# A change to a kernel

A Trainium2 kernel in raw Bass. Each change is traced through the code before it is run; then its result is given, and at the end why.

## The inputs

From the reference program:

~~~python
kernel_name = 'mk_prb_d2_jaxref_r4_91a37f'
~~~

The reference program's inputs, by name, type and shape:

~~~text
L0_attn_x: float32 [1, 4096, 256]
L0_attn_Wq: float32 [1024, 256]
L0_attn_Wk: float32 [1024, 256]
L0_attn_Wv: float32 [1024, 256]
L0_attn_Wo: float32 [256, 1024]
L0_attn_Wg: float32 [16, 256]
L0_attn_Wb: float32 [16, 256]
L0_attn_cq_w: float32 [1024, 1, 4]
L0_attn_cq_b: float32 [1024]
L0_attn_ck_w: float32 [1024, 1, 4]
L0_attn_ck_b: float32 [1024]
L0_attn_cv_w: float32 [1024, 1, 4]
L0_attn_cv_b: float32 [1024]
L0_ffn_router_w: float32 [16, 256]
L0_ffn_router_bias: float32 [16]
L0_ffn_up_proj: float32 [16, 256, 128]
L0_ffn_gate_proj: float32 [16, 256, 128]
L0_ffn_down_proj: float32 [16, 128, 256]
L0_ffn_sh_gate: float32 [256, 256]
L0_ffn_sh_up: float32 [256, 256]
L0_ffn_sh_down: float32 [256, 256]
L1_attn_Wq: float32 [256, 256]
L1_attn_bq: float32 [256]
L1_attn_Wk: float32 [256, 256]
L1_attn_bk: float32 [256]
L1_attn_Wv: float32 [256, 256]
L1_attn_bv: float32 [256]
L1_attn_Wo: float32 [256, 256]
L1_attn_bo: float32 [256]
L1_ffn_router_prob: float32 [4, 512, 4]
L1_ffn_norm_w: float32 [256]
L1_ffn_norm_b: float32 [256]
L1_ffn_q_w: float32 [256, 256]
L1_ffn_q_b: float32 [256]
L1_ffn_k_w: float32 [256, 256]
L1_ffn_k_b: float32 [256]
L1_ffn_v_w: float32 [256, 256]
L1_ffn_v_b: float32 [256]
L1_ffn_o_w: float32 [256, 256]
L1_ffn_o_b: float32 [256]
~~~

## The kernel

This version passes the check below. Parts that the changes do not touch are left out, as marked.

~~~python
from contextlib import ExitStack
import numpy as np
import concourse.bass as bass
from concourse import mybir
F32 = mybir.dt.float32
F16 = mybir.dt.float16
U32 = mybir.dt.uint32
ALU = mybir.AluOpType
ACT = mybir.ActivationFunctionType
AX = mybir.AxisListType
P = 128
T = 4096
D = 256
KC = D // P
NT = T // P
BLK = 512
NB = T // BLK
H0, KD = 16, 64
NPAIR = H0 * KD // P
C = 64
# ... lines 21 to 30 left out
HF = 8
# ... lines 32 to 36 left out
CONST_COLS = {}
def shape_constants():
    p = np.arange(P)
    half, s = p // C, p % C
# ... lines 41 to 49 left out
        doublings.append(((s[:, None] // (2 * w) == t[None, :] // (2 * w)) * (s[:, None] % (2 * w) >= w) * (t[None, :] % (2 * w) < w) + (s[:, None] == t[None, :])) * -1.0)
    couples = (s[:, None] // 2 == t[None, :] // 2) * (s[:, None] % 2 < 1) * (t[None, :] % 2 >= 1) * 1.0
    eye_c = (s[:, None] == t[None, :]).astype(float)
# ... lines 53 to 59 stand in the diff
    keep = np.zeros((P, KC, EX))
    for e in range(EX):
        for c in range(KC):
# ... lines 63 to 73 left out
    at = 0
# ... lines 75 to 82 left out
def spread(ap, shape):
    return ap.to_broadcast(shape)
def looped(nc, eng, count):
    return nc.Fori(0, count, engines=[eng.engine], hint_back_edge=True)
def wait_apart(eng, g, *waits):
    values = [eng.to_reg(value) for _, value in waits]
    eng.wait_ge(g.const_in, 16)
    for (sem, _), value in zip(waits, values):
        eng.wait_ge(sem, value)
def wait_each(eng, *waits):
    for sem, value in waits:
        eng.wait_ge(sem, value)
def phase_norm_router(nc, g, ctx):
    def sb(name, shape, dt=F32):
        return ctx.enter_context(nc.sbuf_tensor(name, shape, dt))
    def ps(name, shape):
        return ctx.enter_context(nc.psum_tensor(name, shape, F32))
    sems = []
    def sem(name):
        sems.append(ctx.enter_context(nc.semaphore(name)))
        return sems[-1]
# ... lines 104 to 124 left out
    both = sb("both", [P, NT, NE])
# ... lines 126 to 159 left out
        sem(s) for s in ("tile_sum_d", "tile_sum_s", "sum_before_d", "n_tok_d", "n_tok_s", "above_d", "n_tile_d", "n_tile_b_d"))
    last_tile_d, last_tile_s, done_by_d, owner_d, owner_s, slot_mm, picked_d, slot_d, slot_s = (
        sem(s) for s in ("last_tile_d", "last_tile_s", "done_by_d", "owner_d", "owner_s", "slot_mm", "picked_d", "slot_d", "slot_s"))
    tail_v, tail_a = sem("tail_v"), sem("tail_a")
    cum_d, rows_d, sums_out = sem("cum_d"), sem("rows_d"), sem("sums_out")
# ... lines 165 to 167 left out
    def _(sp):
# ... lines 169 to 177 left out
        wide = CONST_COLS["slots_before"][0]
# ... lines 179 to 305 left out
        po = nc.gpsimd
# ... lines 307 to 353 left out
        te = nc.tensor
# ... lines 355 to 402 left out
def phase_projections(nc, g, ctx):
    def sb(name, shape, dt=F32):
        return ctx.enter_context(nc.sbuf_tensor(name, shape, dt))
    sems = []
    def sem(name):
        sems.append(ctx.enter_context(nc.semaphore(name)))
        return sems[-1]
# ... lines 410 to 414 left out
    HB = T // HALVES
# ... lines 416 to 431 left out
    conv_in, scaled, cleared, zero_d, tiny_d, slots_out = sem("conv_in"), sem("scaled"), sem("cleared"), sem("zero"), sem("tiny"), sem("slots_out")
# ... lines 433 to 444 left out
    def _(sp):
# ... lines 446 to 466 left out
    def _(pe):
        te = nc.tensor
# ... lines 469 to 488 left out
    def _(act):
# ... lines 490 to 530 left out
    def _(dve):
# ... lines 532 to 537 left out
        def taps(j, n, p, h):
            dve.wait_ge(raw_d, j * NB + (h + 1) * (NB // HALVES))
            rows = conv_of(n, p)[:, h * HB:(h + 1) * HB]
# ... lines 541 to 558 left out
    def _(pool):
        po = nc.gpsimd
        po.memset(zero[:], 0.0).then_inc(zero_d, 1)
        po.memset(tiny[:], 1e-30).then_inc(tiny_d, 1)
        po.memset(raw[:, :, 0:HALO], 0.0).then_inc(cleared, 1)
# ... lines 564 to 571 stand in the diff
        return sems[-1]
    def sem2(name):
        return [sem(f"{name}{x}") for x in range(2)]
    W = [P, NPAIR, C]
# ... lines 576 to 624 stand in the diff
            self.now, self.last, self.before = c + 1, c, c - 1
            self.level = [c * NL + n for n in range(NL + 1)]
            self.chunk = [c * 2 + x for x in range(2)]
            self.begun = [c * 2 + x for x in range(2)]
# ... lines 629 to 636 left out
    def couples(one):
# ... lines 638 to 641 left out
    def _(sp):
        def load_sums(dst, n, swapped, done):
            for x in range(2):
                for h in range(2):
                    half = 1 - h if swapped else h
                    sp.dma_start(dst[half * C:(half + 1) * C, x].rearrange("p n t -> p (n t)"),
                                 spread(g.sums_d[bass.ds(n.chunk[x], 1), h, :], [C, NPAIR * C])).then_inc(done[n.odd], 16)
        def load(name, dst, n):
            src = g.couples_d[name][bass.ds(n.c, 1)].rearrange("a p n t -> p (a n) t")
            return sp.dma_start(dst[:, n.odd].rearrange("p n x t -> p n (x t)"), src)
        def one(post, pre, ahead):
# ... lines 653 to 657 left out
            load_sums(sums, ahead, False, sums_in)
            if ahead.c > 1:
                for x in range(2):
# ... lines 661 to 666 stand in the diff
                for x in range(2):
# ... lines 668 to 691 stand in the diff
                return lambda p, hs: buffer[hs, p, :]
            return lambda p, hs: buffer[hs, r, p, :]
        def of_couple(buffer, r):
            return lambda p, hs: buffer[hs, r // 2, p, r % 2, :]
        def of_const(name):
# ... lines 697 to 748 stand in the diff
                pe.wait_ge(up_d[x], n.level[0])
            else:
                pe.wait_ge(up_d[x], n.level[k - 1])
# ... lines 752 to 770 stand in the diff
            if x == 0:
                pe.wait_ge(tok_d, n.last)
# ... lines 773 to 779 stand in the diff
        def new_outputs(n, x):
            return lambda p, h: product(p, h, p_o, OTHER, of(u), of(qk, n.ring[x]), start=False, stop=p == NPAIR - 1, shared=True)
# ... lines 782 to 791 stand in the diff
            out = p_u[:].rearrange("p n t -> p (n t)")
            if pairs[0] == 0:
# ... lines 794 to 801 stand in the diff
            last = [None] * len(products)
            for p in range(NPAIR):
                for h in range(2):
                    for i, one_product in enumerate(products):
# ... lines 806 to 965 stand in the diff
                act.wait_ge(lowc_d[x], n.level[k + 1])
            a.activation(inv_half[x][:] if k == NL - 1 else inv[x][:], p_low[x][:], ACT.Copy).then_inc(up_d[x], 1)
        def keep_last_inverse(n, x):
# ... lines 969 to 1005 stand in the diff
                             p_u[:].rearrange("p n t -> p (n t)")[:, 0:D], ACT.Copy).then_inc(tok_d, 1)
            if pre is not None:
                for x in range(2):
                    keep_last_inverse(pre, x)
        couples(one)
    @block.vector
    def _(dve):
        v = nc.vector
# ... lines 1014 to 1037 stand in the diff
            dve.wait_ge(w_d, n.ended[x])
            v.tensor_tensor(u[:], p_u[:], per_pair(g.beta, n.chunk[x]), ALU.mult).then_inc(u_d, 1)
# ... lines 1040 to 1046 stand in the diff
            dve.wait_ge(half_d[x], n.level[k])
            v.tensor_tensor(step[x][:], p_pre[x][:], over_pairs(masks[:, k - 1, :]), ALU.mult).then_inc(step_d[x], 1)
        def turn_first(n, x):
            dve.wait_ge(half_d[x], n.level[0])
            dve.wait_ge(inv1_d[x], n.now)
            v.transpose(inv_low[x][:], inv[x][:]).then_inc(lowc_d[x], 1)
        def turn_low(n, x, k):
# ... lines 1054 to 1063 stand in the diff
                turn_low(pre, 0, 1)
                turn_low(pre, 1, 1)
            if post is not None:
                take_state(post, 0)
            if pre is not None:
# ... lines 1069 to 1102 stand in the diff
    def _(pool):
# ... lines 1104 to 1109 stand in the diff
            if n.c > 1:
                pool.wait_ge(att_d[x], n.before)
                pool.wait_ge(relb_d[x], n.before)
                pool.wait_ge(rows_d[x], n.before)
            pool.wait_ge(sums_in[n.odd], n.filled * SUM_LOADS)
            po.tensor_tensor(gaps, sums[:, x], per_pair(g.cum, n.chunk[x]), ALU.subtract).then_inc(diff_d[x], 1)
# ... lines 1116 to 1150 stand in the diff
            po.tensor_copy(place[:, n.odd, :], g.slot[:, bass.ds(n.c, 1), :].rearrange("p a k -> p (a k)")).then_inc(place_d, 1)
            wait_each(pool, (place_d, n.now), (rows_in[n.odd], n.filled))
            for k in range(TOPK):
                po.indirect_dma_start(g.slots_d[:, :], bass.IndirectOffsetOnAxis(ap=place[:, n.odd, k:k + 1], axis=0),
                                      rows[:, n.odd, :], None).then_inc(scattered[n.odd], 16)
        def one(post, pre, ahead):
            if post is not None:
                decay_state(post, 0)
# ... lines 1159 to 1182 stand in the diff
        return ctx.enter_context(nc.sbuf_tensor(name, shape, dt))
    sems = []
    def sem(name):
        sems.append(ctx.enter_context(nc.semaphore("e_" + name)))
        return sems[-1]
    RING = 8
    LEAD = RING - 2
    SUB = BLK // P
# ... lines 1191 to 1200 left out
    banks = [ctx.enter_context(nc.psum_tensor(f"e_bank{n}", [P, BLK], F32)) for n in range(8)]
# ... lines 1202 to 1208 left out
        sem(n) for n in ("xt", "xtc", "gu", "tanh", "silu", "glu", "ht", "htc", "dn", "y"))
# ... lines 1210 to 1215 left out
    def _(sp):
        def load(j):
            if j >= RING:
                sp.wait_ge(xt_d, j - RING + 1)
            sp.dma_start(x_tile[:, j % RING, :], g.slots_d[j * P:(j + 1) * P, :]).then_inc(x_in[j % RING], 16)
# ... lines 1221 to 1238 left out
    def _(pe):
        te = nc.tensor
# ... lines 1241 to 1302 left out
    def _(act):
# ... lines 1304 to 1366 left out
def phase_second_norm(nc, g, ctx):
    def sb(name, shape, dt=F32):
        return ctx.enter_context(nc.sbuf_tensor(name, shape, dt))
    def ps(name):
        return ctx.enter_context(nc.psum_tensor(name, [P, 512], F32))
    sems = []
    def sem(name):
        sems.append(ctx.enter_context(nc.semaphore("s_" + name)))
        return sems[-1]
# ... lines 1376 to 1410 left out
        ps(n) for n in ("ps_xn", "ps_z", "ps_kv", "ps_q", "ps_qk", "ps_v", "ps_sum"))
    w_in, ready, pad_out = sem("w_in"), sem("ready"), sem("pad_out")
    cleared = sem("cleared")
    x_d = [sem(f"x_in{r}") for r in range(2)]
    routed_in = [sem(f"routed_in{r}") for r in range(2)]
    half_d, routed_d, x1_d, st1_d, mv1_d, ve1_d, rs1_d, xn1_d, st2_d, mv2_d, ve2_d, rs2_d, z_d = (
        sem(n) for n in ("half", "routed", "x1", "st1", "mv1", "ve1", "rs1", "xn1", "st2", "mv2", "ve2", "rs2", "z"))
    xnt_d, xns_d, zt_d, zs_d, kv_d, q_d, qk_d, v_d = (sem(n) for n in ("xnt", "xns", "zt", "zs", "kv", "q", "qk", "v"))
    kpre_d, vone_d, kmin_d, kexp_d, kf_d, sum_d, acc_d, qmin_d, qmax_d, qexp_d, qf_d = (
        sem(n) for n in ("kpre", "vone", "kmin", "kexp", "kf", "sum", "acc", "qmin", "qmax", "qexp", "qf"))
# ... lines 1421 to 1446 left out
        rows = "(c p) n -> p c n"
# ... lines 1448 to 1455 left out
        def load(n):
            sp.wait_ge(half_d, n.free)
            sp.dma_start(x_in[:, n.r, :], g.given["x"][bass.ds(n.t * P, P), :]).then_inc(x_d[n.r], 16)
# ... lines 1459 to 1479 left out
        po = nc.gpsimd
# ... lines 1481 to 1525 left out
        te = nc.tensor
# ... lines 1527 to 1688 left out
        def values(n):
            t = n.t
            dve.wait_ge(v_d, t + 1)
            v.tensor_tensor(g.v_one[:, bass.ds(t, 1), :, 0:3:2, :].rearrange("p a n h d -> p (a n) h d"),
                            p_v[:, 0:D].rearrange("p (n h d) -> p n h d", h=2, d=DF), v_b[:].rearrange("p (n h d) -> p n h d", h=2, d=DF),
                            ALU.add).then_inc(vout_d, 1)
# ... lines 1695 to 1716 left out
def phase_attention(nc, g, ctx):
    def sb(name, shape, dt=F32):
        return ctx.enter_context(nc.sbuf_tensor(name, shape, dt))
    sems = []
    def sem(name):
        sems.append(ctx.enter_context(nc.semaphore("a_" + name)))
        return sems[-1]
    HP = HF // 2
    NKT = T // P
    KB = T // BLK
    SUB = BLK // P
# ... lines 1728 to 1743 left out
    keys = sb("keys", [P, HF, T], F16)
# ... lines 1745 to 1769 left out
    p_o = ctx.enter_context(nc.psum_tensor("p_o", [P, BLK], F32))
    p_f = ctx.enter_context(nc.psum_tensor("p_f", [P, BLK], F32))
    w_in, cleared, ready = sem("w_in"), sem("cleared"), sem("ready")
    keys_in = [sem(f"keys_in{n}") for n in range(HP)]
    q_in = [sem(f"q_in{n}") for n in range(HP)]
    s_d, exp_d, pv_d, mm_d, red_d, max_d, neg_d, row_d, rowc_d = (
        sem(n) for n in ("s", "exp", "pv", "mm", "red", "max", "neg", "row", "rowc"))
    o_d, num_d, inv_d, attn_d = sem("o"), sem("num"), sem("inv"), sem("attn")
    lq_in, base_in, dens_d, dene_d, denr_d, nums_d, lin_d, fin_d, bb_d, out_d, out_out = (
        sem(n) for n in ("lq_in", "base_in", "dens", "dene", "denr", "nums", "lin", "fin", "bb", "out", "out_out"))
# ... lines 1780 to 1833 left out
        po = nc.gpsimd
# ... lines 1835 to 1876 left out
        te = nc.tensor
# ... lines 1878 to 2076 left out
        last = NB * HP - 1
# ... lines 2078 to 2083 left out
    runs = []
# ... lines 2085 to 2105 left out
        def sb(name, shape, dt=F32):
            return whole.enter_context(nc.sbuf_tensor(name, shape, dt))
# ... lines 2108 to 2112 left out
        g.beta = sb("beta", [P, NCH, NPAIR])
# ... lines 2114 to 2120 left out
        rows = "(c p) n -> p c n"
# ... lines 2122 to 2189 left out
~~~

## The check

Each version is built for the chip and then run in the instruction-level simulator with its race detector on. The run must end, and the outputs must be finite and agree with the reference within bounds. A version can fail by a data race, a semaphore race, a deadlock, NaN or inf, wrong values, a read of memory that it has not written, or a refusal by the build. The simulator fills memory that was never written with NaN and refuses most reads of bytes that still belong to an earlier tile.

## Change 1, to the kernel above

~~~diff
--- before.py
+++ after.py
@@ -53,7 +53,6 @@
     parts = {
         "eye": eye, "same_head": same_head, "running": running, "future": future,
         "couples": -couples - eye_c, "doublings": np.concatenate(doublings[1:], 1), "eye_c": eye_c,
-        "less_eye": -eye_c,
         "iota": np.tile(np.arange(NE), (P, 1)).astype(float),
         "head_block": (p[:, None] // DL == p[None, :] // DL).astype(float),
     }
@@ -564,8 +563,8 @@
 def phase_delta(nc, g, ctx):
     def sb(name, shape, dt=F32):
         return ctx.enter_context(nc.sbuf_tensor(name, shape, dt))
-    def ps(name):
-        return ctx.enter_context(nc.psum_tensor(name, [P, NPAIR, C], F32))
+    def ps(name, banks=1):
+        return ctx.enter_context(nc.psum_tensor(name, [P, NPAIR, banks * C], F32))
     sems = []
     def sem(name):
         sems.append(ctx.enter_context(nc.semaphore("d_" + name)))
@@ -576,49 +575,64 @@
     NL = LEVELS - 1
     SUM_LOADS = 4
     LAST = NCH // 2 - 1
-    k_t, q_t, v_t = (sb(n, [P, 2, NPAIR, 2, C]) for n in ("k_t", "q_t", "v_t"))
+    kq_t = sb("kq_t", [P, 2, 2, NPAIR, 2, C])
+    k_t, q_t = kq_t[:, 0], kq_t[:, 1]
+    v_t = sb("v_t", [P, 2, NPAIR, 2, C])
     sums = sb("sums", [P, 2, NPAIR, C])
     sums_k = sb("sums_k", [P, 2, NPAIR, C])
     wo = sb("wo", [P, NPAIR, D])
-    grow = sb("grow", [P, 4, NPAIR, C + 1])
+    grow = sb("grow", [P, 2, NPAIR, C + 1])
     rel = sb("rel", [P, 4, NPAIR, C + 1])
-    upper = sb("upper", [P, 4, NPAIR, C])
-    k_g = sb("k_g", [P, 2, NPAIR, C])
+    upper = [sb(f"upper{x}", W) for x in range(2)]
+    upper_wide = sb("upper_wide", [P, 2, NPAIR, 2 * C])
+    k_g, q_g = (sb(n, [P, 2, NPAIR, C]) for n in ("k_g", "q_g"))
+    v_turned = sb("v_turned", W)
+    v_row = sb("v_row", [P, 2, NPAIR, C])
     qk = sb("qk", [P, 4, NPAIR, C])
     inv = [sb(f"inv{x}", W) for x in range(2)]
     inv_half = [sb(f"inv_half{x}", W) for x in range(2)]
     inv_low = [sb(f"inv_low{x}", W) for x in range(2)]
     step = [sb(f"step{x}", W) for x in range(2)]
-    inv_fin = [sb(f"inv_fin{x}", W) for x in range(2)]
+    inv_fin = [sb(f"inv_fin{x}", [P, NPAIR, 2 * C]) for x in range(2)]
     k_row = sb("k_row", [P, 2, NPAIR, C])
     resid = sb("resid", W)
     u = sb("u", W)
     state = sb("state", W)
     state_dec = sb("state_dec", W)
-    o_t = sb("o_t", [P, 2, NPAIR, C])
+    o_t = sb("o_t", [P, NPAIR, 2, C])
     rows = sb("rows", [P, 2, D])
     place = sb("place", [P, 2, TOPK], U32)
     p_pre = [ps(f"pd_pre{x}") for x in range(2)]
     p_low = [ps(f"pd_low{x}") for x in range(2)]
-    p_r, p_o, p_u, p_n = ps("pd_r"), ps("pd_o"), ps("pd_u"), ps("pd_n")
+    p_o, p_u, p_kq = ps("pd_o"), ps("pd_u"), ps("pd_kq", 2)
+    p_r, p_n = (p_kq[:, b * NPAIR // 2:(b + 1) * NPAIR // 2, :].rearrange("p n (a t) -> p (n a) t", t=C) for b in range(2))
     sums_in, sums_k_in, k_in, q_in, v_in = ([sem(f"{n}_in{r}") for r in range(2)] for n in ("sums", "sums_k", "k", "q", "v"))
     rows_in = [sem(f"rows_in{r}") for r in range(2)]
     scattered = [sem(f"scattered{r}") for r in range(2)]
     place_d = sem("place")
     wo_in, cleared = sem("wo_in"), sem("cleared")
-    val_d, res_d, ress_d, w_d, u_d, o_d, ocp_d = (sem(s) for s in ("val", "res", "ress", "w", "u", "o", "ocp"))
+    res_d, ress_d, w_d, u_d, o_d, ocp_d = (sem(s) for s in ("res", "ress", "w", "u", "o", "ocp"))
     new_d, sdec_d, state_d = (sem(s) for s in ("new", "sdec", "state"))
     proj_d, tok_d = sem("proj"), sem("tok")
     diff_d, min_d, grow_d, rel_d, relb_d, qg_d, kg_d = (sem2(s) for s in ("diff", "min", "grow", "rel", "relb", "qg", "kg"))
-    kk_d, qk_d, kr_d, rows_d, upper_d, minus_d, att_d, inv1_d = (
-        sem2(s) for s in ("kk", "qk", "kr", "rows", "upper", "minus", "att", "inv1"))
+    kq_d, kr_d, rows_d, upper_d, minus_d, wide_d, att_d, inv1_d, vt_d, val_d = (
+        sem2(s) for s in ("kq", "kr", "rows", "upper", "minus", "wide", "att", "inv1", "vt", "val"))
     half_d, step_d, lowc_d, upmm_d, up_d = (sem2(s) for s in ("half", "step", "lowc", "upmm", "up"))
     g.used_sems = sems
     def per_pair(t, c):
         return spread(t[:, bass.ds(c, 1), :].rearrange("p a n -> p (a n)").unsqueeze(2), W)
     def over_pairs(ap):
         return spread(ap.unsqueeze(1), W)
+    B32 = C // 2
     SAME, OTHER = range(2)
+    def blocks_of(h):
+        to = (1 - h) * C
+        for a in range(2):
+            for b in range(2):
+                yield (slice(h * C + b * B32, h * C + (b + 1) * B32), slice(a * B32, (a + 1) * B32),
+                       slice(to + a * B32, to + (a + 1) * B32), slice(b * B32, (b + 1) * B32))
+    def half_of(h):
+        return slice(h * C, (h + 1) * C)
     class Couple:
         def __init__(self, c):
             self.c, self.odd = c, c % 2
@@ -661,6 +675,11 @@
                     sp.wait_ge(kr_d[x], ahead.before)
                     sp.wait_ge(kg_d[x], ahead.before)
             load("k", k_t, ahead).then_inc(k_in[ahead.odd], 16)
+            if ahead.c > 1:
+                for x in range(2):
+                    sp.wait_ge(kq_d[x], ahead.before)
+                    sp.wait_ge(qg_d[x], ahead.before)
+            load("q", q_t, ahead).then_inc(q_in[ahead.odd], 16)
             if ahead.c == 0:
                 sp.dma_start(wo[:], g.given["wo_t"].rearrange("(n p) d -> p n d", p=P)).then_inc(wo_in, 16)
             if ahead.c > 0:
@@ -668,24 +687,20 @@
                     sp.wait_ge(grow_d[x], ahead.last)
             load_sums(sums_k, ahead, True, sums_k_in)
             if ahead.c > 1:
-                sp.wait_ge(val_d, ahead.ended[1] - 4)
+                for x in range(2):
+                    sp.wait_ge(vt_d[x], ahead.before)
             load("v", v_t, ahead).then_inc(v_in[ahead.odd], 16)
             if ahead.c > 1:
                 sp.wait_ge(scattered[ahead.odd], ahead.emptied)
             sp.dma_start(rows[:, ahead.odd, :], g.xn_d[bass.ds(ahead.c * P, P), :]).then_inc(rows_in[ahead.odd], 16)
-            if ahead.c > 1:
-                sp.wait_ge(o_d, ahead.ended[1] - 4)
-            load("q", q_t, ahead).then_inc(q_in[ahead.odd], 16)
         couples(one)
         for r in range(2):
             sp.wait_ge(scattered[r], (LAST + 1) // 2 * 32)
     @block.tensor
     def _(pe):
         te = nc.tensor
-        def rows_of(half):
-            return slice(half * C, (half + 1) * C)
         def product(p, h, out, to, lhs, rhs, start=True, stop=True, shared=False):
-            return te.matmul(out[rows_of(h if to == SAME else 1 - h), p, :], lhs(p, rows_of(h)), rhs(p, rows_of(h)), start=start, stop=stop,
+            return te.matmul(out[half_of(h if to == SAME else 1 - h), p, :], lhs(p, half_of(h)), rhs(p, half_of(h)), start=start, stop=stop,
                              skip_group_check=shared)
         def of(buffer, r=None):
             if r is None:
@@ -697,52 +712,35 @@
             return lambda p, hs: g.c(name)[hs, :]
         def wait_keys(n, x):
             pe.wait_ge(k_in[n.odd], n.filled)
+            pe.wait_ge(q_in[n.odd], n.filled)
             if x == 0:
                 if n.c > 1:
                     pe.wait_ge(ress_d, n.ended[1] - 4)
-                elif n.c > 0:
-                    pe.wait_ge(upper_d[0], n.last)
-            else:
-                if n.c > 1:
                     pe.wait_ge(state_d, n.ended[1] - 3)
                 if n.c > 0:
+                    pe.wait_ge(upper_d[1], n.last)
                     pe.wait_ge(att_d[1], n.last)
-        def keys_keys(n, x):
+            else:
+                pe.wait_ge(upper_d[0], n.now)
+                pe.wait_ge(att_d[0], n.now)
+        def keys(n, x):
             key = of_couple(k_t, n.ring[x])
-            return lambda p, h: product(p, h, p_r if x == 0 else p_n, OTHER, key, key)
-        def wait_queries(n, x):
-            pe.wait_ge(q_in[n.odd], n.filled)
-            if x == 0:
-                pe.wait_ge(upper_d[1], n.now)
-                pe.wait_ge(rows_d[1], n.last)
-            else:
-                pe.wait_ge(att_d[0], n.now)
-                if n.c > 0:
-                    pe.wait_ge(state_d, n.ended[0] - 1)
-        def keys_queries(n, x):
-            return lambda p, h: product(p, h, p_n, OTHER, of_couple(k_t, n.ring[x]), of_couple(q_t, n.ring[x]))
-        def wait_key_rows(n, x, ahead):
+            return lambda p, h: product(p, h, p_kq, OTHER, key, lambda p, hs: kq_t[hs, :, n.odd, p, x, :])
+        def wait_key_rows(n, x):
             if x == 0:
                 pe.wait_ge(ocp_d, n.begun[0])
-            elif ahead is not None:
-                pe.wait_ge(upper_d[1], ahead.now)
             else:
-                pe.wait_ge(state_d, n.ended[0])
+                pe.wait_ge(rows_d[0], n.now)
         def key_rows(n, x):
-            return lambda p, h: product(p, h, p_o if x == 0 else p_n, OTHER, of_couple(k_t, n.ring[x]), of_const("eye_c"))
-        def wait_values(n, x, ahead):
-            pe.wait_ge(v_in[n.odd], n.filled)
-            pe.wait_ge(ress_d, n.begun[x])
-            if x == 0 and ahead is not None:
-                pe.wait_ge(upper_d[0], ahead.now)
-        def values(n, x):
-            return lambda p, h: product(p, h, p_r, OTHER, of_couple(v_t, n.ring[x]), of_const("less_eye"), start=p == 0, stop=False, shared=True)
+            return lambda p, h: product(p, h, p_o, OTHER, of_couple(k_t, n.ring[x]), of_const("eye_c"))
         def wait_half(n, x, k):
             if k == 1:
-                pe.wait_ge(minus_d[x], n.now)
+                pe.wait_ge(wide_d[x], n.now)
             pe.wait_ge(lowc_d[x], n.level[k])
         def half(n, x):
-            return lambda p, h: product(p, h, p_pre[x], SAME, of(upper, n.ring[x]), of(inv_low[x]))
+            for p in range(NPAIR):
+                last = te.matmul(p_pre[x][:, p, :], upper_wide[:, x, p, :], inv_low[x][:, p, :], start=True, stop=True)
+            return last
         def wait_up(n, x, k):
             if k == 1:
                 pe.wait_ge(inv1_d[x], n.now)
@@ -752,19 +750,25 @@
             pe.wait_ge(step_d[x], n.level[k])
         def up(n, x, k):
             return lambda p, h: product(p, h, p_low[x], SAME, of(step[x]), of(inv_half[x] if k == NL else inv[x]))
-        def wait_residual(n, x):
+        def wait_residual(n, x, pre):
             pe.wait_ge(kg_d[x], n.now)
             pe.wait_ge(state_d, n.ended[x])
+            if x == 1:
+                pe.wait_ge(ress_d, n.ended[0])
+            elif pre is not None:
+                pe.wait_ge(upper_d[1], pre.now)
+                pe.wait_ge(att_d[1], pre.now)
         def residual(n, x):
-            return lambda p, h: product(p, h, p_r, OTHER, of(k_g, x), of(state), start=False, stop=p == NPAIR - 1, shared=True)
+            return lambda p, h: product(p, h, p_r, OTHER, of(k_g, x), of(state))
         def wait_old(n, x):
             pe.wait_ge(qg_d[x], n.now)
             pe.wait_ge(state_d, n.ended[x])
-            pe.wait_ge(ocp_d, n.begun[x])
             if x == 0:
-                pe.wait_ge(rows_d[0], n.now)
+                pe.wait_ge(rows_d[1], n.now)
+            else:
+                pe.wait_ge(ocp_d, n.begun[1])
         def old_outputs(n, x):
-            return lambda p, h: product(p, h, p_o, SAME, of(state), of_couple(q_t, n.ring[x]), start=p == 0, stop=False, shared=True)
+            return lambda p, h: product(p, h, p_o, SAME, of(state), of(q_g, x), start=p == 0, stop=False, shared=True)
         def wait_updates(n, x):
             pe.wait_ge(up_d[x], n.level[NL])
             pe.wait_ge(ress_d, n.ended[x])
@@ -773,7 +777,9 @@
             else:
                 pe.wait_ge(u_d, n.begun[1])
         def updates(n, x):
-            return lambda p, h: product(p, h, p_u, SAME, of(inv_fin[x]), of(resid))
+            for p in range(NPAIR):
+                last = te.matmul(p_u[:, p, :], inv_fin[x][:, p, :], resid[:, p, :], start=True, stop=True)
+            return last
         def wait_outputs(n, x):
             pe.wait_ge(att_d[x], n.now)
             pe.wait_ge(u_d, n.ended[x])
@@ -782,10 +788,11 @@
         def wait_new(n, x, pre):
             pe.wait_ge(rows_d[x], n.now)
             pe.wait_ge(u_d, n.ended[x])
-            if pre is not None:
-                pe.wait_ge(att_d[x], pre.now)
-            else:
-                pe.wait_ge(state_d, n.ended[x])
+            if x == 1:
+                pe.wait_ge(state_d, n.ended[1])
+            elif pre is not None:
+                pe.wait_ge(upper_d[1], pre.now)
+                pe.wait_ge(att_d[1], pre.now)
         def new_state(n, x):
             return lambda p, h: product(p, h, p_n, OTHER, of(k_row, x), of(u))
         def project(n, pairs):
@@ -794,8 +801,7 @@
                 pe.wait_ge(wo_in, 16)
                 pe.wait_ge(ocp_d, n.ended[1])
             for p in pairs:
-                for x in range(2):
-                    last = te.matmul(out[x * C:(x + 1) * C, 0:D], o_t[:, x, p, :], wo[:, p, :], start=p == 0, stop=p == NPAIR - 1)
+                last = te.matmul(out[:, 0:D], o_t[:, p].rearrange("p x t -> p (x t)"), wo[:, p, :], start=p == 0, stop=p == NPAIR - 1)
             if pairs[-1] == NPAIR - 1:
                 last.then_inc(proj_d, 1)
         def over_heads(*products):
@@ -806,160 +812,147 @@
                         if one_product is not None:
                             last[i] = one_product(p, h)
             return last
+        def halves(n, x, k):
+            wait_half(n, x, k)
+            half(n, x).then_inc(half_d[x], 1)
         def one(post, pre, ahead):
-            if pre is not None:
-                wait_half(pre, 0, 1)
-            if post is not None:
-                wait_residual(post, 0)
-            low, res = over_heads(half(pre, 0) if pre is not None else None, residual(post, 0) if post is not None else None)
-            if pre is not None:
-                low.then_inc(half_d[0], 1)
-            if post is not None:
+            if post is not None:
+                wait_residual(post, 0, pre)
+                wait_old(post, 0)
+                _, res = over_heads(old_outputs(post, 0), residual(post, 0))
                 res.then_inc(res_d, 1)
             if pre is not None:
-                wait_half(pre, 1, 1)
-                wait_queries(pre, 0)
-                low, asked = over_heads(half(pre, 1), keys_queries(pre, 0))
-                low.then_inc(half_d[1], 1)
-                asked.then_inc(qk_d[0], 1)
-            if post is not None:
-                wait_old(post, 0)
-                over_heads(old_outputs(post, 0))
+                halves(pre, 0, 1)
+                halves(pre, 1, 1)
+            if post is not None:
                 wait_updates(post, 0)
-                wait_values(post, 1, None)
-                new, kept = over_heads(updates(post, 0), values(post, 1))
-                new.then_inc(w_d, 1)
-                kept.then_inc(val_d, 1)
+                updates(post, 0).then_inc(w_d, 1)
             if pre is not None:
                 wait_up(pre, 0, 1)
                 over_heads(up(pre, 0, 1))[0].then_inc(upmm_d[0], 1)
                 wait_up(pre, 1, 1)
             if post is not None:
+                wait_new(post, 0, pre)
+            raised, new = over_heads(up(pre, 1, 1) if pre is not None else None, new_state(post, 0) if post is not None else None)
+            if pre is not None:
+                raised.then_inc(upmm_d[1], 1)
+            if post is not None:
+                new.then_inc(new_d, 1)
+            if pre is not None:
+                halves(pre, 0, 2)
+                halves(pre, 1, 2)
+                wait_up(pre, 0, 2)
+            if post is not None:
+                wait_residual(post, 1, pre)
+            raised, res = over_heads(up(pre, 0, 2) if pre is not None else None, residual(post, 1) if post is not None else None)
+            if pre is not None:
+                raised.then_inc(upmm_d[0], 1)
+            if post is not None:
+                res.then_inc(res_d, 1)
+            if pre is not None:
+                wait_up(pre, 1, 2)
+            if post is not None:
                 wait_outputs(post, 0)
-            raised, out = over_heads(up(pre, 1, 1) if pre is not None else None, new_outputs(post, 0) if post is not None else None)
+            raised, out = over_heads(up(pre, 1, 2) if pre is not None else None, new_outputs(post, 0) if post is not None else None)
             if pre is not None:
                 raised.then_inc(upmm_d[1], 1)
             if post is not None:
                 out.then_inc(o_d, 1)
             if pre is not None:
-                wait_half(pre, 0, 2)
-            if post is not None:
-                wait_new(post, 0, pre)
-            low, new = over_heads(half(pre, 0) if pre is not None else None, new_state(post, 0) if post is not None else None)
-            if pre is not None:
-                low.then_inc(half_d[0], 1)
-            if post is not None:
+                halves(pre, 0, 3)
+            if post is not None:
+                wait_updates(post, 1)
+                updates(post, 1).then_inc(w_d, 1)
+            if pre is not None:
+                halves(pre, 1, 3)
+            if post is not None:
+                wait_old(post, 1)
+                wait_new(post, 1, pre)
+                _, new = over_heads(old_outputs(post, 1), new_state(post, 1))
                 new.then_inc(new_d, 1)
             if pre is not None:
-                wait_half(pre, 1, 2)
-                over_heads(half(pre, 1))[0].then_inc(half_d[1], 1)
-                wait_up(pre, 0, 2)
-            if post is not None:
-                wait_residual(post, 1)
-            raised, res = over_heads(up(pre, 0, 2) if pre is not None else None, residual(post, 1) if post is not None else None)
+                wait_up(pre, 0, 3)
+            if post is not None:
+                wait_outputs(post, 1)
+            raised, out = over_heads(up(pre, 0, 3) if pre is not None else None, new_outputs(post, 1) if post is not None else None)
             if pre is not None:
                 raised.then_inc(upmm_d[0], 1)
             if post is not None:
-                res.then_inc(res_d, 1)
-            if pre is not None:
-                wait_up(pre, 1, 2)
-                wait_queries(pre, 1)
-                raised, asked = over_heads(up(pre, 1, 2), keys_queries(pre, 1))
-                raised.then_inc(upmm_d[1], 1)
-                asked.then_inc(qk_d[1], 1)
-            if post is not None:
-                wait_old(post, 1)
-                over_heads(old_outputs(post, 1))
-                wait_updates(post, 1)
-                over_heads(updates(post, 1))[0].then_inc(w_d, 1)
-            if pre is not None:
-                wait_half(pre, 0, 3)
-                over_heads(half(pre, 0))[0].then_inc(half_d[0], 1)
-                wait_half(pre, 1, 3)
-            if post is not None:
-                wait_outputs(post, 1)
-            low, out = over_heads(half(pre, 1) if pre is not None else None, new_outputs(post, 1) if post is not None else None)
-            if pre is not None:
-                low.then_inc(half_d[1], 1)
-            if post is not None:
                 out.then_inc(o_d, 1)
-            if pre is not None:
-                wait_up(pre, 0, 3)
-            if post is not None:
-                wait_new(post, 1, pre)
-            raised, new = over_heads(up(pre, 0, 3) if pre is not None else None, new_state(post, 1) if post is not None else None)
-            if pre is not None:
-                raised.then_inc(upmm_d[0], 1)
-            if post is not None:
-                new.then_inc(new_d, 1)
             if pre is not None:
                 wait_up(pre, 1, 3)
             if ahead is not None:
                 wait_keys(ahead, 0)
-            raised, keyed = over_heads(up(pre, 1, 3) if pre is not None else None, keys_keys(ahead, 0) if ahead is not None else None)
+            raised, keyed = over_heads(up(pre, 1, 3) if pre is not None else None, keys(ahead, 0) if ahead is not None else None)
             if pre is not None:
                 raised.then_inc(upmm_d[1], 1)
             if ahead is not None:
-                keyed.then_inc(kk_d[0], 1)
-            if pre is not None:
-                wait_half(pre, 0, 4)
+                keyed.then_inc(kq_d[0], 1)
+            if pre is not None:
+                halves(pre, 0, 4)
+                halves(pre, 1, 4)
+                wait_up(pre, 0, 4)
+                wait_key_rows(pre, 0)
+                raised, turned = over_heads(up(pre, 0, 4), key_rows(pre, 0))
+                raised.then_inc(upmm_d[0], 1)
+                turned.then_inc(kr_d[0], 1)
+            if post is not None:
+                project(post, range(0, NPAIR // 2))
+            if pre is not None:
+                wait_up(pre, 1, 4)
             if ahead is not None:
                 wait_keys(ahead, 1)
-            low, keyed = over_heads(half(pre, 0) if pre is not None else None, keys_keys(ahead, 1) if ahead is not None else None)
-            if pre is not None:
-                low.then_inc(half_d[0], 1)
+            raised, keyed = over_heads(up(pre, 1, 4) if pre is not None else None, keys(ahead, 1) if ahead is not None else None)
+            if pre is not None:
+                raised.then_inc(upmm_d[1], 1)
             if ahead is not None:
-                keyed.then_inc(kk_d[1], 1)
-            if pre is not None:
-                wait_half(pre, 1, 4)
-                wait_key_rows(pre, 0, ahead)
-                low, turned = over_heads(half(pre, 1), key_rows(pre, 0))
-                low.then_inc(half_d[1], 1)
-                turned.then_inc(kr_d[0], 1)
-            if post is not None:
-                project(post, range(0, NPAIR // 2))
-            if pre is not None:
-                wait_up(pre, 0, 4)
-                wait_key_rows(pre, 1, ahead)
-                raised, turned = over_heads(up(pre, 0, 4), key_rows(pre, 1))
+                keyed.then_inc(kq_d[1], 1)
+            if pre is not None:
+                halves(pre, 0, 5)
+                halves(pre, 1, 5)
+            if post is not None:
+                project(post, range(NPAIR // 2, NPAIR))
+            if pre is not None:
+                wait_up(pre, 0, 5)
+                wait_key_rows(pre, 1)
+                raised, turned = over_heads(up(pre, 0, 5), key_rows(pre, 1))
                 raised.then_inc(upmm_d[0], 1)
                 turned.then_inc(kr_d[1], 1)
-                wait_up(pre, 1, 4)
-                wait_values(pre, 0, ahead)
-                raised, kept = over_heads(up(pre, 1, 4), values(pre, 0))
-                raised.then_inc(upmm_d[1], 1)
-                kept.then_inc(val_d, 1)
-                for x in range(2):
-                    wait_half(pre, x, 5)
-                    over_heads(half(pre, x))[0].then_inc(half_d[x], 1)
-            if post is not None:
-                project(post, range(NPAIR // 2, NPAIR))
-            if pre is not None:
-                for x in range(2):
-                    wait_up(pre, x, 5)
-                    over_heads(up(pre, x, 5))[0].then_inc(upmm_d[x], 1)
+                wait_up(pre, 1, 5)
+                over_heads(up(pre, 1, 5))[0].then_inc(upmm_d[1], 1)
         pe.wait_ge(g.const_in, 16)
         couples(one)
     @block.scalar
     def _(act):
         a = nc.scalar
-        act.wait_ge(cleared, 2)
+        act.wait_ge(cleared, 5)
         def grown(n, x):
-            r = n.ring[x]
-            if n.c > 1:
-                act.wait_ge(sdec_d, n.older[x])
-                act.wait_ge(kg_d[x], n.before)
-                act.wait_ge(qg_d[x], n.before)
+            if n.c > 0:
+                act.wait_ge(sdec_d, n.previous[x])
+                act.wait_ge(kg_d[x], n.last)
+                act.wait_ge(qg_d[x], n.last)
             act.wait_ge(sums_k_in[n.odd], n.filled * SUM_LOADS)
-            a.activation(grow[:, r, :, 1:], sums_k[:, x], ACT.Exp).then_inc(grow_d[x], 1)
+            a.activation(grow[:, x, :, 1:], sums_k[:, x], ACT.Exp).then_inc(grow_d[x], 1)
         def related(n, x):
             act.wait_ge(min_d[x], n.now)
             gaps = rel[:, n.ring[x], :, 1:]
             a.activation(gaps, gaps, ACT.Exp).then_inc(rel_d[x], 1)
-        def residual(n, x):
-            act.wait_ge(w_d, n.begun[x])
-            act.wait_ge(res_d, n.ended[x])
-            a.activation(resid[:], p_r[:], ACT.Copy, scale=-1.0).then_inc(ress_d, 1)
+        def keep_values(n, x, h):
+            if h == 0:
+                if n.c > 0:
+                    act.wait_ge(ress_d, n.previous[x])
+                act.wait_ge(vt_d[x], n.now)
+            for from_p, from_t, to_p, to_t in blocks_of(h):
+                last = a.activation(v_row[to_p, x, :, to_t], v_turned[from_p, :, from_t], ACT.Copy)
+            if h == 1:
+                last.then_inc(val_d[x], 1)
+        def widen(n, x):
+            if n.c > 0:
+                act.wait_ge(half_d[x], n.level[0])
+            act.wait_ge(minus_d[x], n.now)
+            for h in range(2):
+                last = a.activation(upper_wide[half_of(h), x, :, half_of(h)], upper[x][half_of(h)], ACT.Copy)
+            last.then_inc(wide_d[x], 1)
         def keep_inverse(n, x, k):
             act.wait_ge(upmm_d[x], n.level[k])
             if k < NL:
@@ -969,37 +962,44 @@
             if n.c > 0:
                 act.wait_ge(w_d, n.previous[x])
             act.wait_ge(upmm_d[x], n.level[NL])
-            a.activation(inv_fin[x][:], p_low[x][:], ACT.Copy).then_inc(up_d[x], 1)
+            for h in range(2):
+                last = a.activation(inv_fin[x][half_of(h), :, half_of(h)], p_low[x][half_of(h)], ACT.Copy)
+            last.then_inc(up_d[x], 1)
         def keep_outputs(n, x):
             act.wait_ge(proj_d, n.last)
             act.wait_ge(o_d, n.ended[x])
-            a.activation(o_t[:, x], p_o[:], ACT.Copy).then_inc(ocp_d, 1)
+            a.activation(o_t[:, :, x, :], p_o[:], ACT.Copy).then_inc(ocp_d, 1)
         def one(post, pre, ahead):
-            if post is not None:
-                residual(post, 0)
-            if pre is not None:
-                for x in range(2):
-                    grown(pre, x)
+            if pre is not None:
+                grown(pre, 0)
             if ahead is not None:
                 related(ahead, 0)
             if pre is not None:
                 for x in range(2):
                     keep_inverse(pre, x, 1)
-            if post is not None:
-                keep_outputs(post, 0)
             if ahead is not None:
                 related(ahead, 1)
-            if post is not None:
-                residual(post, 1)
-            if pre is not None:
+            if pre is not None:
+                grown(pre, 1)
                 for x in range(2):
                     keep_inverse(pre, x, 2)
             if post is not None:
+                keep_outputs(post, 0)
+            if pre is not None:
+                keep_inverse(pre, 0, 3)
+            if post is not None:
                 keep_outputs(post, 1)
             if pre is not None:
-                for k in (3, 4):
-                    for x in range(2):
-                        keep_inverse(pre, x, k)
+                keep_values(pre, 0, 0)
+                keep_inverse(pre, 1, 3)
+                keep_values(pre, 0, 1)
+                keep_inverse(pre, 0, 4)
+                keep_values(pre, 1, 0)
+                keep_inverse(pre, 1, 4)
+                keep_values(pre, 1, 1)
+            if ahead is not None:
+                for x in range(2):
+                    widen(ahead, x)
             if post is not None:
                 act.wait_ge(proj_d, post.now)
                 a.activation(g.attn_tok[:, bass.ds(post.c, 1), :].rearrange("p a d -> p (a d)"),
@@ -1014,24 +1014,34 @@
         v.memset(state[:], 0.0).then_inc(state_d, 1)
         masks = g.c("doublings").rearrange("p (n t) -> p n t", n=NL)
         def take_upper(n, x):
-            dve.wait_ge(kk_d[x], n.now)
+            dve.wait_ge(kq_d[x], n.now)
             dve.wait_ge(relb_d[x], n.now)
-            up = upper[:, n.ring[x]]
-            v.tensor_tensor(up, (p_r if x == 0 else p_n)[:], up, ALU.mult).then_inc(upper_d[x], 1)
+            v.tensor_tensor(upper[x][:], p_kq[:, :, 0:C], upper[x][:], ALU.mult).then_inc(upper_d[x], 1)
         def take_rows(n, x):
             if n.c > 0:
                 dve.wait_ge(new_d, n.previous[x])
             dve.wait_ge(rel_d[x], n.now)
             dve.wait_ge(kr_d[x], n.now)
-            v.tensor_tensor(k_row[:, x], (p_o if x == 0 else p_n)[:], spread(rel[:, n.ring[x], :, C:C + 1], W),
-                            ALU.mult).then_inc(rows_d[x], 1)
+            v.tensor_tensor(k_row[:, x], p_o[:], spread(rel[:, n.ring[x], :, C:C + 1], W), ALU.mult).then_inc(rows_d[x], 1)
+        def turn_values(n, x):
+            dve.wait_ge(v_in[n.odd], n.filled)
+            if x == 1:
+                dve.wait_ge(val_d[0], n.now)
+            elif n.c > 0:
+                dve.wait_ge(val_d[1], n.last)
+            v.transpose(v_turned[:], v_t[:, n.odd, :, x, :]).then_inc(vt_d[x], 1)
+        def residual(n, x):
+            dve.wait_ge(w_d, n.begun[x])
+            dve.wait_ge(val_d[x], n.now)
+            dve.wait_ge(res_d, n.ended[x])
+            v.tensor_tensor(resid[:], v_row[:, x], p_r, ALU.subtract).then_inc(ress_d, 1)
         def attention(n, x):
             r = n.ring[x]
             if n.c > 1:
                 dve.wait_ge(o_d, n.older[x])
             dve.wait_ge(rel_d[x], n.now)
-            dve.wait_ge(qk_d[x], n.now)
-            v.tensor_tensor(qk[:, r], p_n[:], rel[:, r, :, 1:], ALU.mult).then_inc(att_d[x], 1)
+            dve.wait_ge(kq_d[x], n.now)
+            v.tensor_tensor(qk[:, r], p_kq[:, :, C:2 * C], rel[:, r, :, 1:], ALU.mult).then_inc(att_d[x], 1)
         def take_updates(n, x):
             dve.wait_ge(new_d, n.begun[x])
             dve.wait_ge(o_d, n.begun[x])
@@ -1040,7 +1050,7 @@
         def take_state(n, x):
             dve.wait_ge(sdec_d, n.ended[x])
             dve.wait_ge(new_d, n.ended[x])
-            v.tensor_tensor(state[:], state_dec[:], p_n[:], ALU.add).then_inc(state_d, 1)
+            v.tensor_tensor(state[:], state_dec[:], p_n, ALU.add).then_inc(state_d, 1)
         def mask_step(n, x, k):
             if k == 1:
                 dve.wait_ge(upmm_d[x], n.level[0])
@@ -1054,10 +1064,11 @@
             dve.wait_ge(upmm_d[x], n.level[k])
             v.transpose(inv_low[x][:], p_low[x][:]).then_inc(lowc_d[x], 1)
         def one(post, pre, ahead):
+            if post is not None:
+                residual(post, 0)
             if pre is not None:
                 mask_step(pre, 0, 1)
                 mask_step(pre, 1, 1)
-                attention(pre, 0)
             if post is not None:
                 take_updates(post, 0)
             if pre is not None:
@@ -1069,34 +1080,44 @@
                 mask_step(pre, 0, 2)
                 mask_step(pre, 1, 2)
                 turn_low(pre, 0, 2)
-                attention(pre, 1)
+            if post is not None:
+                residual(post, 1)
+            if pre is not None:
                 turn_low(pre, 1, 2)
+                mask_step(pre, 0, 3)
             if post is not None:
                 take_updates(post, 1)
             if pre is not None:
-                mask_step(pre, 0, 3)
                 mask_step(pre, 1, 3)
+            if post is not None:
+                take_state(post, 1)
+            if pre is not None:
                 turn_low(pre, 0, 3)
-            if post is not None:
-                take_state(post, 1)
-            if pre is not None:
+                turn_values(pre, 0)
                 turn_low(pre, 1, 3)
             if ahead is not None:
                 take_upper(ahead, 0)
             if pre is not None:
                 mask_step(pre, 0, 4)
+                mask_step(pre, 1, 4)
+            if ahead is not None:
+                attention(ahead, 0)
+            if pre is not None:
+                turn_low(pre, 0, 4)
+                take_rows(pre, 0)
+                turn_values(pre, 1)
+                turn_low(pre, 1, 4)
             if ahead is not None:
                 take_upper(ahead, 1)
             if pre is not None:
-                mask_step(pre, 1, 4)
-                take_rows(pre, 0)
-                turn_low(pre, 0, 4)
-                take_rows(pre, 1)
-                turn_low(pre, 1, 4)
                 mask_step(pre, 0, 5)
                 mask_step(pre, 1, 5)
             if ahead is not None:
+                attention(ahead, 1)
                 turn_first(ahead, 0)
+            if pre is not None:
+                take_rows(pre, 1)
+            if ahead is not None:
                 turn_first(ahead, 1)
         couples(one)
     @block.gpsimd
@@ -1104,6 +1125,9 @@
         po = nc.gpsimd
         po.memset(grow[:], 1.0).then_inc(cleared, 1)
         po.memset(rel[:], 0.0).then_inc(cleared, 1)
+        po.memset(upper_wide[:], 0.0).then_inc(cleared, 1)
+        for x in range(2):
+            po.memset(inv_fin[x][:], 0.0).then_inc(cleared, 1)
         pool.wait_ge(cleared, 2)
         def decays(n, x):
             gaps = rel[:, n.ring[x], :, 1:]
@@ -1116,35 +1140,35 @@
             pool.wait_ge(diff_d[x], n.now)
             po.tensor_tensor(gaps, gaps, over_pairs(g.c("future")), ALU.add).then_inc(min_d[x], 1)
         def grow_keys(n, x):
-            r = n.ring[x]
             if n.c > 0:
                 pool.wait_ge(res_d, n.previous[x])
             pool.wait_ge(grow_d[x], n.now)
             pool.wait_ge(k_in[n.odd], n.filled)
-            po.tensor_tensor(k_g[:, x], k_t[:, n.odd, :, x, :], grow[:, r, :, 0:C], ALU.mult).then_inc(kg_d[x], 1)
+            po.tensor_tensor(k_g[:, x], k_t[:, n.odd, :, x, :], grow[:, x, :, 0:C], ALU.mult).then_inc(kg_d[x], 1)
         def grow_queries(n, x):
+            if n.c > 0:
+                pool.wait_ge(o_d, n.previous[x])
             pool.wait_ge(grow_d[x], n.now)
-            pool.wait_ge(qk_d[x], n.now)
-            q = q_t[:, n.odd, :, x, :]
-            po.tensor_tensor(q, q, grow[:, n.ring[x], :, 1:], ALU.mult).then_inc(qg_d[x], 1)
+            pool.wait_ge(q_in[n.odd], n.filled)
+            po.tensor_tensor(q_g[:, x], q_t[:, n.odd, :, x, :], grow[:, x, :, 1:], ALU.mult).then_inc(qg_d[x], 1)
         def decay_state(n, x):
             pool.wait_ge(grow_d[x], n.now)
             pool.wait_ge(state_d, n.ended[x])
-            po.tensor_tensor(state_dec[:], state[:], spread(grow[:, n.ring[x], :, C:C + 1], W), ALU.mult).then_inc(sdec_d, 1)
+            po.tensor_tensor(state_dec[:], state[:], spread(grow[:, x, :, C:C + 1], W), ALU.mult).then_inc(sdec_d, 1)
         def scale_rel(n, x):
-            if n.c > 1:
-                pool.wait_ge(half_d[x], n.level[0] - NL)
+            if n.c > 0:
+                pool.wait_ge(inv1_d[x], n.last)
+                pool.wait_ge(wide_d[x], n.last)
             pool.wait_ge(rel_d[x], n.now)
-            po.tensor_tensor(upper[:, n.ring[x]], rel[:, n.ring[x], :, 0:C], per_pair(g.beta, n.chunk[x]), ALU.mult).then_inc(relb_d[x], 1)
+            po.tensor_tensor(upper[x][:], rel[:, n.ring[x], :, 0:C], per_pair(g.beta, n.chunk[x]), ALU.mult).then_inc(relb_d[x], 1)
         def minus_eye(n, x):
             pool.wait_ge(upper_d[x], n.now)
-            up = upper[:, n.ring[x]]
-            po.tensor_tensor(up, up, over_pairs(g.c("eye_c")), ALU.subtract).then_inc(minus_d[x], 1)
+            po.tensor_tensor(upper[x][:], upper[x][:], over_pairs(g.c("eye_c")), ALU.subtract).then_inc(minus_d[x], 1)
         def first_inverse(n, x):
             if n.c > 0:
                 pool.wait_ge(upmm_d[x], n.level[0] - 1)
             pool.wait_ge(minus_d[x], n.now)
-            po.tensor_tensor(inv[x][:], upper[:, n.ring[x]], over_pairs(g.c("couples")), ALU.mult).then_inc(inv1_d[x], 1)
+            po.tensor_tensor(inv[x][:], upper[x][:], over_pairs(g.c("couples")), ALU.mult).then_inc(inv1_d[x], 1)
         def scatter(n):
             if n.c > 1:
                 pool.wait_ge(scattered[n.odd], n.emptied)
@@ -1159,24 +1183,25 @@
             if ahead is not None:
                 for x in range(2):
                     decays(ahead, x)
-            if pre is not None:
+                scale_rel(ahead, 0)
+            if post is not None:
+                decay_state(post, 1)
+            if pre is not None:
+                grow_keys(pre, 0)
                 grow_queries(pre, 0)
-                grow_keys(pre, 0)
             if ahead is not None:
-                for x in range(2):
-                    scale_rel(ahead, x)
-            if post is not None:
-                decay_state(post, 1)
+                scale_rel(ahead, 1)
+            if pre is not None:
+                grow_keys(pre, 1)
+            if post is not None:
+                scatter(post)
             if pre is not None:
                 grow_queries(pre, 1)
-                grow_keys(pre, 1)
-            if post is not None:
-                scatter(post)
             if ahead is not None:
-                for x in range(2):
-                    minus_eye(ahead, x)
-                for x in range(2):
-                    first_inverse(ahead, x)
+                minus_eye(ahead, 0)
+                first_inverse(ahead, 0)
+                minus_eye(ahead, 1)
+                first_inverse(ahead, 1)
         couples(one)
 def phase_experts(nc, g, ctx):
     def sb(name, shape, dt=F32):
~~~

### Trace

1. The hunks, in the diff's order.
- Constants: `less_eye` dropped.
- `ps` gains `banks`; `p_kq` is two banks wide, with `p_r`, `p_n` as views of it.
- SBUF: `kq_t` holds k and q; `grow` shrinks to 2 slots, `upper` to one per x; new `upper_wide`, `q_g`, `v_turned`, `v_row`; wider `inv_fin`; `o_t` reordered.
- Semaphores: `kk_d`, `qk_d` become `kq_d`; `wide_d`, `vt_d` are new; `val_d` is split per x.
- SP: q loads after k; v waits on `vt_d`.
- PE: one keys product for k and q; 128-row `half`, `updates`, `project`; the values product goes; new order.
- ACT: `keep_values`, `widen`; the residual moves to DVE.
- DVE: `turn_values`, `residual`; `attention` moves to ahead.
- Pool: three more memsets, `q_g`, new order.

2. PSUM space. NPAIR = 16*64/128 = 8, so [P,8,64] fp32 is 2048 bytes, one bank. Two `p_pre`, two `p_low`, `p_o` and `p_u` take six; `p_kq` at [P,8,128] takes two. The total is 8. Pairs 0-3 of `p_kq` form the first bank (`p_r`), pairs 4-7 the second (`p_n`). A keys output is 128 columns, 512 bytes, and never crosses a bank.

3. SBUF growth in bytes: -4160 (grow) -4096 (upper) +8192 (wide) +4096 (`q_g`) +2048 +4096 (values) +4096 (`inv_fin`) -256 (constant) = +14016. The printed buffers of this phase come to about 128 KiB. The persistent ones are largely left out, so the total cannot be formed.

4. Keys operand. `kq_t[hs, :, n.odd, p, x, :]` is [64,2,64], 128 moving columns, into `p_kq[half, p, :]`. Columns 0:64 are k'k and 64:128 k'q, which is what `take_upper` and `attention` read. Partitions come from dim 0 only. Whether the builder wants equal ranks is not shown; the element counts agree.

5. Are the values turned correctly? The Trainium skill says the DVE transposes 32x32 blocks only. So `v_turned[64h+32b+r, 32a+c]` = v[64h+32b+c, 32a+r]. `blocks_of` copies this to partition 64(1-h)+32a+r, column 32b+c: token by channel, in the OTHER half, where `residual` writes `p_r`. The sign: formerly -( -v + kS), now `v_row - p_r`. They are equal, so dropping `less_eye` loses nothing.

6. Block-diagonal operands. `upper_wide` and `inv_fin` need zeros off the diagonal. Pool memsets them, and ACT starts with `act.wait_ge(cleared, 5)`. PE reads only after `wide_d` or `up_d`, both from ACT, so the zeros are ordered. `pool.wait_ge(cleared, 2)` follows five increments of one in-order queue; the first two are `grow` and `rel`, the ones Pool needs. `project` with `o_t[:, p]` flattened gives rows x*64+t, as the two old half writes did.

7. Does a PE write meet an unread `p_kq`? For ahead c=2 (post 0, pre 1), `wait_keys` x=0 asks `ress_d` >= 6-4 = 2, both residuals of couple 0; `state_d` >= 3, the memset plus two states; `upper_d[1]`, `att_d[1]` >= 2. x=1 asks `upper_d[0]`, `att_d[0]` >= 3. The post-0 residual waits `upper_d[1]`, `att_d[1]` >= pre.now; the x=1 residual waits `ress_d`; x=1 `new_state` waits `state_d` >= ended[1]. All readers are covered. DVE reading `p_r` beside PE writing `p_n` is two banks.

8. `p_o`: key_rows 0 waits `ocp_d` begun[0], key_rows 1 waits `rows_d[0]`, old_outputs 0 waits `rows_d[1]`, old_outputs 1 waits `ocp_d` begun[1]. The accumulation: `start=p == 0` clears one half's quadrants, later pairs overwrite clear bits, `new_outputs` adds. key_rows does not fall between old and new. `p_u` sees no other writer between the two project parts.

9. Single-slot buffers. `grow[:, x]` for couple c waits `sdec_d` previous, `kg_d` and `qg_d` last: its three readers. `upper[x]` waits `inv1_d` and `wide_d` last, its last readers. `upper_wide` waits `half_d` level[0], all five halves before. `q_g` waits `o_d`, later than old_outputs on PE. `v_turned` x=1 waits `val_d[0]`, x=0 waits `val_d[1]` of the last couple; `v_row` waits `ress_d` previous. In `keep_values` and `widen` only the last ACTIVATE increments; the Trainium skill gives ScalarE a strict FIFO queue, though it does not state same-engine completion for this pattern in as many words. Some doubt stays there, small.

10. DMA waits. q(c) overwrites q(c-2) after `kq_d`, `qg_d` >= c-1, and k after `kr_d`, `kg_d`; PE issues key_rows after keys, so k's first reader is covered too. v waits `vt_d`, its only reader now. Every waiter of `q_in[odd]` has passed before it is raised again.

11. Deadlock, middle body, PE against DVE. res(post,0) -> DVE residual -> updates -> take_updates -> new_state(0) with up(pre,1,1) -> turn_low 1, take_state 0 -> half 2 -> res(post,1), which needs `state_d` from take_state 0 -> DVE residual 1, after turn_low(0,2), fed by the same PE group. Updates 1 then feed take_updates 1, placed after mask_step(0,3), whose half precedes updates 1 on PE. new_state(1) needs `ocp_d` begun[1]: ACT's keep_outputs 0 follows keep_inverse(·,2), fed by earlier PE work. take_state 1 then frees keys(ahead,0).

12. Second part. keys(ahead,1) shares a group with up(pre,1,4); turn_low(1,4) waits for it, and DVE has take_upper 0 and attention 0 earlier. key_rows 1 waits `rows_d[0]`: take_rows 0 stands before, fed by key_rows 0. turn_values 1 waits `val_d[0]`, which ACT gives after keep_inverse(1,3), fed by turn_low(1,3), earlier on DVE. ACT widen waits half 5 and `minus_d`; keep_inverse 4 is ahead of it, so up 5 is not held.

13. Pool and SP. decay_state(post,1) waits take_state 0, and grown(pre,1) waits that decay; A and Pool orders agree. grow_queries(pre,0) waits `o_d` of post 0, which needs only scale_rel(ahead,0)-independent work. first_inverse(ahead,0) waits up 4. SP's rows load waits on scatter(post) last, after k, q and v are issued, so keys(ahead) is not blocked.

14. Ends. The first body has only ahead=0: keys 0, then keys 1 after upper and attention; `widen` skips its half wait at c=0. The last body has post only: `wait_new` and `wait_residual` skip pre's waits, already met a body earlier. `over_heads` handles None.

15. Weighing. No fault is found. The riskiest new access is the residual and state sharing banks with the keys product; it is closed by `pe.wait_ge(state_d, n.ended[1] - 3)` and the `ress_d`, `upper_d[1]`, `att_d[1]` waits beside it. What remains is unseen SBUF space and the builder's view of a 3-D moving operand. The forecast is a pass.

Verdict before the run: it passes the check (chance of passing: 82 in 100).

### Result

The version failed with a data race.

~~~text
PsumBankConflict: PSUM bank conflict (core 0): PE WRITE(pd_o) and the earlier PE WRITE(pd_o) both use PSUM bank 4, partitions 64-95, and nothing orders them: the earlier instruction is PE instruction #1178 and engine PE is only synchronized with PE instructions through #1139. PSUM collision: two Tensor Engine matmuls from different row tiles (stationary operands at SBUF partitions 64 and 0, tiling mode 64x64) write the same PSUM bank quadrant (partitions 64-127 and 64-127) without ordering. The PE array runs different row tiles of one tiling mode concurrently; on trn2 this is NRT error 1004 (PSUM_COLLISION) at 4 or more fp32 columns per matmul and silently wrong sums at 1-2 columns.
Prior Instruction I-4638 :  PE Matmult out=[dt.float32@pd_o_set+33216:[[512, 64], [1, 64]]] in=[dt.float32@q_g_set+66496:[[1024, 64], [1, 64]], dt.float32@state_set+33216:[[512, 64], [1, 64]]] start_tensor_calc=False stop_tensor_calc=False tile_size=(64, 64) tile_position=(64, 64) 
Current Instruction I-4645 :  PE Matmult out=[dt.float32@pd_o_set+32768:[[512, 64], [1, 64]]] in=[dt.float32@qk_set+512:[[2048, 64], [1, 64]], dt.float32@u_set:[[512, 64], [1, 64]]] start_tensor_calc=False stop_tensor_calc=False tile_size=(64, 64) tile_position=(0, 64) 
~~~

## Trying a fix

Both writes are x=1 of a couple. Prior I-4638 is `old_outputs`: `q_g_set+66496` is partition 64, slot 1, pair 7; `SAME` puts row tile 64 on partitions 64-127. Current I-4645 is `new_outputs`: `qk_set+512` is slot 1, pair 0, h=0; `OTHER` puts row tile 0 there. Formerly `updates(post, 1)` followed `old_outputs(post, 1)`, so `w_d`, then `u_d`, ordered them. The change issues `updates` first and groups `over_heads(old_outputs(post, 1), new_state(post, 1))` after it; the `u_d` wait now proves nothing about that group. A repair can make PE wait for a completion after the last old product. `new_d`, on the closing `new_state`, supplies it with the order kept. The x=0 pair still has `updates` between; other switches of row tile on `pd_o` wait on `rows_d[1]` or `ocp_d`.

~~~diff
--- before.py
+++ after.py
@@ -782,4 +782,6 @@
             return last
         def wait_outputs(n, x):
+            if x == 1:
+                pe.wait_ge(new_d, n.ended[1])
             pe.wait_ge(att_d[x], n.now)
             pe.wait_ge(u_d, n.ended[x])
~~~

The count `n.ended[1]` on `new_d` is reached only by the `new_state` group issued just before, whose last product follows the last old product. The wait depends on nothing later, so it adds no deadlock, and later `new_d` increments come after it in PE order. Keys, residual and new state all use `OTHER`, so `p_kq` has no such switch. What remains is a hidden fault in later couples, wrong values, or the unseen end of the run. Chance of passing: 85 in 100.

The patched version passed the check.

The pass bears out the forecast: once PE waits for `new_d`, the row-tile conflict on `pd_o` is gone and no second fault shows. It is a simulator result; the patched version was not run on a chip. The patch cures the fault. The definition of `n.ended` is in lines left out; that `n.ended[1]` on `new_d` counts the x=1 `new_state` of the couple is read from the same count in `take_state`. With the patch `new_outputs(post, 1)`, and `up(pre, 0, 3)` grouped with it, start only after `new_state(post, 1)` completes. The change's order of issue stays.

## Why change 1 failed

The deciding rule is on the PSUM page of the Trainium skill and in the message: different row tiles of one tiling mode may not write one bank quadrant at once, and software must order them. A chip is exposed too: the page reports error 1004 at four or more columns, and these products have 64. Whether they overlap in time was not run.

The trace in hindsight. Step 8 went wrong. It listed what lets `old_outputs` start, then closed with "`new_outputs` adds", assuming that two PE writes to `p_o` are ordered by their issue. It never compared row tiles, nor asked which wait of `wait_outputs` follows the old outputs.

The printed `product` shows what to compare: the stationary rows are `half_of(h)` and the output rows depend on `to`, so `SAME` then `OTHER` reaches one quadrant from two row tiles. Tracing each wait back to the PE work that feeds it would have shown the gap for x=1. For x=0 the chain `res_d`, `ress_d`, `w_d`, `u_d` still orders the pair.

Step 11 set out the order of updates and new state for deadlock only. Step 15 is false where it says that no fault is found and that only the SBUF space and the builder's view of an operand remain open.

To carry over. When a change alters the order of tiled matmuls around a PSUM bank, or the waits between them, compare the row tiles of successive writers of each quadrant, whether they accumulate or not. Where the row tiles differ in one tiling mode, check that the later writer's semaphore waits trace back to the completion of PE work issued at or after the earlier writer's last matmul, or that an explicit drain stands between the two.
